# A change to a kernel

A Trainium2 kernel in raw Bass. Each change is traced through the code before it is run; then its result is given, and at the end why.

## The inputs

From the reference program:

~~~python
kernel_name = 'mk_decoder_preln_d2_seqx_r8_962f89'
~~~

The reference program's inputs, by name, type and shape:

~~~text
x: float32 [16, 64, 128]
ctx_1024: float32 [16, 64, 128]
mask_Bx1x1xS2_fk0: float32 [16, 1, 1, 64]
L0_attn_Wq: float32 [128, 128]
L0_attn_Wk: float32 [32, 128]
L0_attn_Wv: float32 [32, 128]
L0_attn_Wp: float32 [128, 128]
L0_attn_q_gain: float32 [16]
L0_xattn_Wq: float32 [128, 128]
L0_xattn_bq: float32 [128]
L0_xattn_Wk: float32 [128, 128]
L0_xattn_bk: float32 [128]
L0_xattn_Wv: float32 [128, 128]
L0_xattn_bv: float32 [128]
L0_xattn_Wo: float32 [128, 128]
L0_xattn_bo: float32 [128]
L0_ffn_gate_w: float32 [128, 8]
L0_ffn_w1: float32 [8, 128, 512]
L0_ffn_w2: float32 [8, 512, 128]
L0_ffn_w3: float32 [8, 128, 512]
L1_attn_Wqk_w: float32 [256, 128]
L1_attn_Wqk_b: float32 [256]
L1_attn_Wv_w: float32 [128, 128]
L1_attn_Wv_b: float32 [128]
L1_attn_Wn_w: float32 [16, 128]
L1_attn_Wn_b: float32 [16]
L1_attn_Wo_w: float32 [128, 128]
L1_attn_Wo_b: float32 [128]
L1_ffn_w1: float32 [128, 512]
L1_ffn_b1: float32 [512]
L1_ffn_w2: float32 [512, 128]
L1_ffn_b2: float32 [128]
~~~

## The kernel

This version passes the check below. Parts that the changes do not touch are left out, as marked.

~~~python
from contextlib import ExitStack
import numpy as np
import concourse.bass as bass
from concourse import mybir
F32 = mybir.dt.float32
BF16 = mybir.dt.bfloat16
I32 = mybir.dt.int32
ALU = mybir.AluOpType
ACT = mybir.ActivationFunctionType
X = mybir.AxisListType.X
P = 128
D = 128
BATCH, SEQ = 16, 64
NT = BATCH * SEQ // P
NQ = NT // 2
H, HD, NG, NR = 16, 8, 4, 4
E, F, FC = 8, 512, 4
# ... lines 18 to 20 left out
GRID256 = 1.5 * 2.0 ** 15
# ... lines 22 to 29 left out
DEEP = 3
# ... lines 31 to 35 left out
UNITS_OF = [(2 * n * P + E * (P - 1)) // P for n in SIZE]
UNITS = sum(UNITS_OF)
UNIT = [(g, j) for g in range(NGRP) for j in range(UNITS_OF[g])]
# ... lines 39 to 45 stand in the diff
    'X': -100, 'Y': 300, 'add': 100, 'again': -30, 'best': -10, 'bias': -30, 'blend0': -10, 'blend1': -30,
    'down': -300, 'exps': 10, 'front': -10, 'gT': -100, 'gTin': -300, 'gadd': -300, 'gains': -100, 'gate': 100,
    'gelu0': -100, 'gelu1': 300, 'gnorm': 30, 'got': 30, 'gpow': 300, 'gstats': 100, 'gu': -30, 'h': 300,
    'ha1': 100, 'home': -30, 'kept': 100, 'lgcopy': 300, 'logits': 300, 'maxT': 30, 'mix': -100, 'mults': -100,
    'near': -10, 'nexp': -300, 'nodes0': 300, 'nodes1': -30, 'norm': 30, 'pT': -10, 'pTin': 30, 'pad': 100,
# ... lines 51 to 57 stand in the diff
    'zout': -100, 'zpow': 300,}
LANDING = {'scat': 3.0, 'gath': 2.8, 'W': 5.0, 'X': 2.6, 'Y': 4.2}
AHEAD = 3
LATENCY = {"tensor": 0.26, "scalar": 0.12, "vector": 0.08, "pool": 0.06, "sp": 0.05}
WARM = 0.18
# ... lines 63 to 68 stand in the diff
    st = {}
    def add(name, i, engine, cost, after, bank=None, emptied_by=()):
        st[name, i] = (engine, cost, [a for a in after if a and a[1] >= 0], bank, emptied_by)
    where = {j: n for n, j in enumerate(JOBS)}
    a_jobs, d_jobs = ([n for n, (L, _) in enumerate(JOBS) if L == k] for k in "AD")
    for n, (L, t) in enumerate(JOBS):
        def before(name, n=n):
            return name, n - DEEP
        A, masked = L == "A", L != "D"
        k = a_jobs.index(n) if A else 0
        x_from = {"A": None, "B": ("update", where["A", t]), "D": ("comb", t)}[L]
# ... lines 80 to 107 stand in the diff
            add("qadd", n, "vector", 0.45, [("maxT", n)])
            add("again", n, "tensor", 1.56 if A else 1.05, [("qadd", n)], "FU", [("exps", n)])
            add("exps", n, "scalar", 1.07, [("again", n), before("values")])
        add("values", n, "tensor", 1.92, [("exps" if masked else "shift", n), L == "D" and ("add", n), A and ("qkvout", n),
# ... lines 112 to 126 stand in the diff
    add("gains", 0, "vector", 0.75, [])
    add("params", 0, "vector", 0.2, [("front", a_jobs[2])])
# ... lines 129 to 135 left out
        add("tnT", i, "tensor", 0.22, [("tn", i)], "Mp", [("tnin", i)])
# ... lines 137 to 175 left out
    for p in range(NQ):
# ... lines 177 to 191 left out
        for k in range(2):
            add(f"zh{k}", p, "tensor", 0.8, [("zTin", p), k == 1 and ("zh0", p)], ("Qp", "Mp")[k], [(f"ha{k}", p)])
# ... lines 194 to 202 stand in the diff
            turn_of[name, i] = name, last[name]
        last[name] = i
    for s in st:
        st[s][2][:] = [a for a in st[s][2] if a in st]
    return st, turn_of
def plan():
    st, turn_of = stages()
    followers, path = {}, {}
    for s, (_, _, after, _, _) in st.items():
# ... lines 212 to 226 left out
    missing = {s: len(st[s][2]) for s in st}
    for s in st:
# ... lines 229 to 235 stand in the diff
            empties.setdefault(r, []).append(s)
    def banks(s):
        return ("FU0", "FU1") if st[s][3] == "FU" else (st[s][3],)
    events = [(t, 1, ()) for t in free_at.values()]
    while events:
        now = min(e[0] for e in events)
# ... lines 242 to 254 left out
        for e in engines:
            can = [s for s in ready[e] if not any(full.get(k) for k in banks(s)) and turn_of.get(s) not in waiting] if free_at[e] <= now else []
            if e == "tensor" and not can and free_at[e] <= now and any(ev[2] for ev in events):
# ... lines 258 to 266 left out
                fill_at = now + PACE
                events.append((free_at[e], 1, ()))
            if can:
                s = max(can, key=lambda c: (urgency[c], c))
                ready[e].remove(s)
                order[e].append(s)
                waiting.discard(s)
# ... lines 274 to 280 stand in the diff
def build(nc, d, out):
    ctx = ExitStack()
    with ctx:
        def sb(name, shape, dt=F32):
            return ctx.enter_context(nc.sbuf_tensor(name, shape, dt))
        def sem(name):
            return ctx.enter_context(nc.semaphore(name))
        def carve(tensor):
            at = [0]
            def take(*shape):
# ... lines 291 to 301 left out
        ident, emask = const(P), const(4)
# ... lines 303 to 307 left out
        param = carve(params_a)
        w_qkv, w_p, gain = param(192), param(D), param(20)
        params = sb("params", [P, d["params"].shape[1]])
        param = carve(params)
        w_out, b_out = {}, {}
        w_q, w_k, w_v, b_q, b_k, b_v = {}, {}, {}, {}, {}, {}
        for L, n in (("B", D), ("D", D + H)):
            w_q[L], w_k[L], w_v[L], w_out[L] = param(2 * P), param(2 * P), param(n), param(D)
# ... lines 316 to 321 stand in the diff
        ones = sb("ones", [P, P])
        ones_b = sb("ones_b", [P, P], BF16)
# ... lines 324 to 328 left out
        alphas = sb("alphas", [P, 4])
        inv_alphas = sb("inv_alphas", [P, 4])
        alpha20 = sb("alpha20", [P, 20])
        cgain, sgain = sb("cgain", [P, 20, HD]), sb("sgain", [P, 20, HD])
        e20, ginv = sb("e20", [P, 20]), sb("ginv", [P, 4, 1])
        mask_row = sb("mask_row", [1, NT * P + P])
        shared = sb("keyT", [P, 8 * NT * P])
        keyT = shared[:, :].rearrange("p (c e n) -> p c e n", c=2, e=4)
        textv = sb("textv", [P, NT, H, AUG])
        stats = sb("stats", [P, NT, 6])
        mv = sb("mv", [P, NT, 2])
        powed = sb("powed", [P, 2, NT])
        rstd = sb("rstd", [P, NT])
# ... lines 342 to 344 left out
        small = sb("small", [P, 4])
        xn = sb("xn", [P, DEEP, D])
        xint = sb("xint", [P, DEEP, D])
        gam = sb("gam", [P, 4, 1])
        xnT = sb("xnT", [P, DEEP, P])
        xintT = sb("xintT", [P, DEEP, P], BF16)
        qkv = sb("qkv", [P, 2, 160])
        vn = sb("vn", [P, DEEP, D + H])
# ... lines 353 to 360 stand in the diff
        vtok = sb("vtok", [P, 4, NG, AUG])
        qT = sb("qT", [P, DEEP, 2, P])
        keys = sb("keys", [P, DEEP, 2, 4, P])
        pT = sb("pT", [P, DEEP, H, 64])
        rden = sb("rden", [P, H])
# ... lines 366 to 372 stand in the diff
        xall = sb("xall", [P, NT, D])
        xallT = sb("xallT", [P, 2, 2, P])
        xg = sb("xg", [P, WB, D])
# ... lines 376 to 397 left out
        mult = by_group("mult", lambda n, _: [P, 2, n], shared=False)
# ... lines 399 to 414 left out
        fo = sb("fo", [P, 2 * D])
# ... lines 416 to 418 left out
        Sp = ctx.enter_context(nc.psum_tensor("Sp", [P, 1024], F32))
        FU = ctx.enter_context(nc.psum_tensor("FU", [P, 2, 512], F32))
        Qp = ctx.enter_context(nc.psum_tensor("Qp", [P, 512], F32))
        Op = ctx.enter_context(nc.psum_tensor("Op", [P, 512], F32))
        Mp = ctx.enter_context(nc.psum_tensor("Mp", [P, 512], F32))
        AC = ctx.enter_context(nc.psum_tensor("AC", [P, 512], F32))
        dma_x, dma_text, dma_const, dma_param_a, dma_param = (sem(n) for n in (
            "x_loaded", "text_loaded", "consts_loaded", "params_a_loaded", "params_loaded"))
        w_loaded, xg_loaded, y_stored = ([sem(f"{n}{i}") for i in range(WB)] for n in ("w_loaded", "xg_loaded", "y_stored"))
# ... lines 428 to 433 left out
        tsum_ready, tnorm_ready, tn_ready = sem("tsum_ready"), sem("tnorm_ready"), sem("tn_ready")
        mask_loaded, tk_mm, tk_in, tv_mm, tv_in = (sem(n) for n in ("mask_loaded", "tk_mm", "tk_in", "tv_mm", "tv_in"))
# ... lines 436 to 442 stand in the diff
        Z = {n: sem("Z_" + n) for n in "b1_ready var_ready rstd_ready xn_ready xT_mm xT_in h_mm h_in node_ready f_ready gelu_ready out_mm fin".split()}
        Z["hq_ready"] = [sem(f"Z_hq_ready{k}") for k in range(2)]
# ... lines 445 to 447 left out
        def nth(n, kinds):
            return sum(k in kinds for k in kind[:n])
# ... lines 450 to 454 left out
        def _(sp):
            sp.dma_start(params_a[:, :], d["params_a"]).then_inc(dma_param_a, 16)
            sp.dma_start(text[:, :, :], d["ctx"].rearrange("(t p) n -> p t n", p=P)).then_inc(dma_text, 16)
            sp.dma_start(params[:, :], d["params"]).then_inc(dma_param, 16)
            sp.dma_start(mask_row[:, :], d["mask"]).then_inc(mask_loaded, 16)
# ... lines 460 to 483 left out
            pieces = dict(W=weights_in, X=rows_in, Y=rows_out)
# ... lines 485 to 492 left out
        def _(pool):
# ... lines 494 to 518 left out
                nc.gpsimd.tensor_tensor(x[:, t, :], x[:, t, :], b_out[kind[n]], ALU.add).then_inc(S["biased"], 1)
# ... lines 520 to 556 left out
            pieces = dict(h=unit_h, bias=add_out_bias, scat=scatter, gath=gather, rstd=rstd_one, rms=rms_power, tnorm=text_norms, prstd=rstd_experts, gpow=powers_match,
# ... lines 558 to 561 left out
        def _(pe):
            mm, tr = nc.tensor.matmul, nc.tensor.transpose
            reader = {}
            def fill(bank, *readers):
                for r in reader.get(bank, ()):
                    pe.wait_ge(*r)
                reader[bank] = readers
# ... lines 569 to 574 left out
            def gate_up(v):
                u, half = divmod(v, 2)
# ... lines 577 to 618 left out
            def project(n):
                L, b = kind[n], n % DEEP
                pe.wait_ge(S["xT_in"], n + 1)
                if L == "A":
                    if n == 0:
                        pe.wait_ge(tern_ready, 1)
                    fill("Mp", (S["qkv_in"], nth(n, "A") + 1))
                    mm(Mp[:, 0:192], xintT[:, b, :], tern[:, 0:192], start=True, stop=True).then_inc(S["proj_mm"], 1)
                    return
                fill("Qp", (S["took"], n + 1))
                pe.wait_ge(dma_param, 16)
# ... lines 630 to 652 stand in the diff
                pe.wait_ge(text_in, i + 1)
                pe.wait_ge(dma_param, 16)
# ... lines 655 to 657 left out
            def turn(n):
                b = n % DEEP
                fill("Qp", (S["took"], n + 1))
                pe.wait_ge(S["rotated"], nth(n, "A") + 1)
# ... lines 662 to 695 left out
            def scores(n):
                L = kind[n]
                fill("Sp", (S["shifted"], n + 1))
# ... lines 699 to 706 stand in the diff
                i = nth(n, "AB")
                fill("Mp", (S["q_shifted"], i + 1))
# ... lines 709 to 712 left out
            def scores_again(n):
# ... lines 714 to 719 left out
                by_key(n, FU, kind[n] != "A").then_inc(S["again_mm"], 1)
            def values(n):
# ... lines 722 to 803 left out
            def turn_last(p):
                pe.wait_ge(Z["xn_ready"], p + 1)
                turn_two(Qp, "Qp", xz, Z["xT_mm"], (Z["xT_in"], p + 1))
            def hidden(k):
                def piece(p):
                    bank, name = ((Qp, "Qp"), (Mp, "Mp"))[k]
                    fill(name, (Z["h_in"], 2 * p + k + 1))
                    pe.wait_ge(Z["xT_in"], p + 1)
# ... lines 812 to 815 left out
                    ins.then_inc(Z["h_mm"], 1)
                return piece
            def last_out(p):
                fill("Mp", (Z["fin"], p + 1))
                for k in range(2):
                    pe.wait_ge(Z["hq_ready"][k], p + 1)
# ... lines 822 to 828 stand in the diff
                        "Op": Op[:, 0:384], "Sp": Sp[:, 0:384]}[SPARE[k]]
                fill(SPARE[k])
                mm(bank, identb[:, :], causal_b[:, :].unsqueeze(1).to_broadcast([P, 6, 64]), start=True, stop=True)
            pieces = dict(keep_warm=keep_warm, xT=turn_x, proj=project, turn=turn, scores=scores, maxT=turn_max,
# ... lines 833 to 839 left out
        def _(act):
            act.dma_start(x[:, :, :], d["x"].rearrange("(t p) n -> p t n", p=P)).then_inc(dma_x, 16)
            act.dma_start(consts[:, :], d["consts"]).then_inc(dma_const, 16)
            def copy(o, i):
                return nc.scalar.activation(o, i, ACT.Copy)
            def copy_two(o, bank):
                return copy(o.rearrange("p t n -> p (t n)"), bank[:, 0:256])
            def unit_out(u):
# ... lines 848 to 851 left out
                copy(uu[:, u % NB, :], FU[:, u % 2, 256:512]).then_inc(C["u_in"], 1)
            def x_turned(n):
                b = n % DEEP
                act.wait_ge(S["xT_mm"], n + 1)
                if n >= DEEP:
# ... lines 857 to 862 stand in the diff
            def qkv_out(n):
                i = nth(n, "A")
                act.wait_ge(S["proj_mm"], n + 1)
                if i >= 2:
# ... lines 867 to 874 stand in the diff
                i = nth(n, "D")
                act.wait_ge(S["added"], i + 1)
                if i >= 4:
                    act.wait_ge(S["normed"], [m for m in range(n) if kind[m] == "D"][i - 4] + 1)
                nc.scalar.activation(nexp[:, i % 4, :], vn[:, n % DEEP, D:D + H], ACT.Exp, scale=-1.0).then_inc(S["n_in"], 1)
            def take(n):
                L, b = kind[n], n % DEEP
                if L == "A":
                    act.wait_ge(S["turn_mm"], nth(n, "A") + 1)
                else:
                    act.wait_ge(S["proj_mm"], n + 1)
                if n >= DEEP:
                    act.wait_ge(S["scores_mm"], n - DEEP + 1)
                    act.wait_ge(S["again_mm"], nth(n - DEEP + 1, "AB"))
                if L == "A":
# ... lines 890 to 892 left out
                    ins.then_inc(S["took"], 1)
                    return
# ... lines 895 to 910 stand in the diff
                i = nth(n, "AB")
                act.wait_ge(S["again_mm"], i + 1)
                if n >= DEEP:
                    act.wait_ge(S["pv_mm"], n - DEEP + 1)
                nc.scalar.activation(pT[:, n % DEEP, :, :].rearrange("p h q -> p (h q)"), FU[:, :, :].rearrange("p c n -> p (c n)"),
                                     ACT.Exp, scale=SCALE).then_inc(S["exps_ready"], 1)
            def y_turned(n):
                b = n % DEEP
                act.wait_ge(S["yT_mm"], n + 1)
                if n >= DEEP:
                    act.wait_ge(S["out_mm"], n - DEEP + 1)
                if kind[n] == "A":
                    nc.scalar.activation(yintT[:, b, :], AC[:, 0:P], ACT.Copy, bias=-MAGIC).then_inc(S["yT_in"], 1)
                else:
                    copy(yT[:, b, :], (AC if OUT_BANK[kind[n]] == "AC" else Op)[:, 0:P]).then_inc(S["yT_in"], 1)
# ... lines 926 to 985 left out
            pieces = dict(xTin=x_turned, qkvout=qkv_out, take=take, exps=exps, nexp=decay, tkin=text_keys_in,
                          yTin=y_turned,
                          textin=text_turned, tnin=tnorm_turned, pTin=quarter_turned, zexp=route_exps,
# ... lines 989 to 993 left out
        def _(dve):
            v = nc.vector
            count = [0]
            def link(ins):
                count[0] += 1
                ins.then_inc(step, 1)
                dve.wait_ge(step, count[0])
            def moments(tiles):
# ... lines 1002 to 1006 left out
                link(ins)
                tt = slice(tiles[0], tiles[-1] + 1)
# ... lines 1009 to 1018 stand in the diff
            for i, (a, b) in enumerate(parts):
                v.tensor_reduce(wabs[:, i:i + 1], w_qkv[:, a:b], X, ALU.add, apply_absolute_value=True)\
                    .then_inc(wabs_ready, 1)
            v.tensor_reduce(wabs[:, 3:4], w_p, X, ALU.add, apply_absolute_value=True).then_inc(wabs_ready, 1)
            def job_stats(n):
                L, t = kind[n], tile[n]
                if L == "B":
                    dve.wait_ge(S["x_updated"], job("A", t) + 1)
                if L == "D":
                    dve.wait_ge(C["x_updated"], t + 1)
# ... lines 1029 to 1050 left out
            def ternary(_):
                for i, (a, b) in enumerate(parts + ((192, 320),)):
                    src = w_qkv[:, a:b] if i < 3 else w_p
# ... lines 1054 to 1056 left out
                v.tensor_scalar(tern[:, :], tq[:, :], MAGIC, None, ALU.subtract).then_inc(tern_ready, 1)
            def gains(_):
# ... lines 1059 to 1066 left out
            def front(n):
                L, t, b = kind[n], tile[n], n % DEEP
                dve.wait_ge(S["rstd_ready"], n + 1)
                if n >= DEEP:
                    dve.wait_ge(S["xT_mm"], n - DEEP + 1)
                if L == "A":
# ... lines 1073 to 1080 stand in the diff
            def rotate_a(n):
                i = nth(n, "A")
                b = i % 2
                dve.wait_ge(S["qkv_in"], i + 1)
                if i:
                    dve.wait_ge(S["rms_ready"], i)
# ... lines 1087 to 1112 stand in the diff
                    dve.wait_ge(S["pv_mm"], n - DEEP + 1)
                    if kind[n - DEEP] == "D":
                        dve.wait_ge(S["n_in"], nth(n - DEEP + 1, "D"))
                v.tensor_tensor(vn[:, n % DEEP, :], Mp[:, 0:D + H], b_v["D"], ALU.add).then_inc(S["added"], 1)
# ... lines 1117 to 1121 left out
            def shift(n):
                dve.wait_ge(S["scores_mm"], n + 1)
                sc = Sp[:, :].rearrange("p (h k) -> p h k", h=H)
                if kind[n] == "D":
                    if n >= DEEP:
                        dve.wait_ge(S["pv_mm"], n - DEEP + 1)
# ... lines 1128 to 1137 left out
            def shift_queries(n):
# ... lines 1139 to 1143 left out
            def norm(n):
                L, b = kind[n], n % DEEP
                dve.wait_ge(S["pv_mm"], n + 1)
                if n >= DEEP:
                    dve.wait_ge(S["yT_mm"], n - DEEP + 1)
                if L == "D":
                    j = nth(n, "D")
                    dve.wait_ge(S["n_in"], j + 1)
                    v.tensor_tensor(y[:, b, :, :], Op[:, 0:D].rearrange("p (h c) -> p h c", c=HD),
                                    nexp[:, j % 4, :].unsqueeze(2).to_broadcast([P, H, HD]), ALU.mult).then_inc(S["normed"], 1)
                    return
                o = Op[:, 0:OW].rearrange("p (h c) -> p h c", c=AUG)
                if n:
                    dve.wait_ge(S["normed"], n)
                link(v.reciprocal(rden[:, :], o[:, :, HD]))
                v.tensor_tensor(y[:, b, :, :], o[:, :, 0:HD], rden[:, :].unsqueeze(2).to_broadcast([P, H, HD]), ALU.mult)\
                    .then_inc(S["normed"], 1)
            def quantise_y(n):
                i, b = nth(n, "A"), n % DEEP
# ... lines 1163 to 1176 stand in the diff
                    v.tensor_tensor(x[:, t, :], x[:, t, :], (AC if OUT_BANK[L] == "AC" else Op)[:, 0:D], ALU.add)\
                        .then_inc(S["x_updated"], 1)
            def two(t0):
                return x[:, t0:t0 + 2, :].rearrange("p t n -> p (t n)")
# ... lines 1181 to 1210 left out
            def table(g):
# ... lines 1212 to 1283 left out
            def nodes(p, k):
# ... lines 1285 to 1289 left out
                v.tensor_scalar(n_, f, MAGIC, MAGIC, ALU.add, ALU.subtract).then_inc(Z["node_ready"], 1)
                dve.wait_ge(Z["node_ready"], 2 * p + k + 1)
                v.scalar_tensor_tensor(f, f, 0.5, n_, ALU.add, ALU.subtract).then_inc(Z["f_ready"], 1)
            def blend(p, k):
                a, b = g0[:, k, :], g1[:, k, :]
                if p:
                    dve.wait_ge(Z["out_mm"], p)
                dve.wait_ge(Z["gelu_ready"], 2 * p + k + 1)
                dve.wait_ge(Z["f_ready"], 2 * p + k + 1)
# ... lines 1299 to 1301 left out
                v.tensor_scalar(hq[:, 2 * k:2 * k + 2, :].rearrange("p c n -> p (c n)"), b, GRID256, GRID256,
                                ALU.add, ALU.subtract).then_inc(Z["hq_ready"][k], 1)
            def finish(p):
# ... lines 1305 to 1314 stand in the diff
                link(v.reciprocal(norms[:, :], norms[:, :]))
            def with_params(_):
                dve.wait_ge(dma_param, 16)
                v.tensor_scalar(b1x[:, :], f_b1, FIX / 64, None, ALU.mult).then_inc(Z["b1_ready"], 1)
# ... lines 1319 to 1324 left out
            def experts_stats(q):
                dve.wait_ge(S["x_updated"], max(job("B", 2 * q), job("B", 2 * q + 1)) + 1)
# ... lines 1327 to 1342 left out
            def match_norm(p):
# ... lines 1344 to 1349 left out
                if p:
                    dve.wait_ge(Z["xT_mm"], p)
# ... lines 1352 to 1356 left out
            def add_rows(p):
                dve.wait_ge(G["got_mm"], p + 1)
                v.tensor_tensor(two(2 * p), two(2 * p), Op[:, 0:256], ALU.add).then_inc(G["x_updated"], 1)
                dve.wait_ge(G["x_updated"], p + 1)
                moments([2 * p, 2 * p + 1]).then_inc(Z["var_ready"], 1)
            def last_norm(p):
                dve.wait_ge(Z["rstd_ready"], p + 1)
                dve.wait_ge(G["xT_mm"], p + 1)
# ... lines 1365 to 1371 stand in the diff
                          home=home_slots, near=near, kept=keep, tern=ternary, gains=gains, tsum=text_sums, mults=mults, gate=gate, comb=combine, gstats=match_stats, gnorm=match_norm,
                          best=best_row, gadd=add_rows, znorm=last_norm, nodes0=lambda p: nodes(p, 0),
                          nodes1=lambda p: nodes(p, 1), blend0=lambda p: blend(p, 0), blend1=lambda p: blend(p, 1),
                          finish=finish)
            for stage, i in order["vector"]:
                pieces[stage](i)
def layout(a):
# ... lines 1379 to 1384 left out
    def slots(m, fill=0.0):
# ... lines 1386 to 1388 left out
    def wide(v, n=P):
        return np.broadcast_to(np.asarray(v, f).reshape(1, -1), (n, np.asarray(v).size))
    eye = np.eye(P, dtype=f)
    at = np.arange(P) % 64
    emask = (np.arange(P)[:, None] // 16 % 4 == np.arange(4)).astype(f)
    keep = np.arange(64)[None, :] <= at[:, None]
    keepT = at[:, None] <= np.arange(64)[None, :]
    inv = f(1.0) / np.power(f(10000.0), np.arange(0, HD, 2, dtype=f) / f(HD)).astype(f)
# ... lines 1397 to 1409 left out
    def column(b, ones=None):
        o = slots(b.reshape(1, -1)).reshape(H, 16)
        if ones:
            o[:, ones[0]] = ones[1]
        return o.reshape(2, P).T
    def split(c):
        return np.stack([np.where(emask[:, e:e + 1] > 0, c, f(0)) for e in range(4)], 2)
    params = [slots(a[n + "Wq"]), slots(a[n + "Wk"]), a[n + "Wv"], a[n + "Wo"]]
    params += [column(a[n + "bq"], (HD, 1.0)), split(column(a[n + "bk"], (AUG, -1.0))), wide(a[n + "bv"]), wide(a[n + "bo"])]
    wqk, bqk = a["L1_attn_Wqk_w"], a["L1_attn_Wqk_b"]
# ... lines 1420 to 1426 stand in the diff
    return {
        "mask": np.concatenate([aug, a["mask_Bx1x1xS2_fk0"].reshape(-1)])[None].astype(f),
# ... lines 1429 to 1449 left out
~~~

## The check

Each version is built for the chip and then run in the instruction-level simulator with its race detector on. The run must end, and the outputs must be finite and agree with the reference within bounds. A version can fail by a data race, a semaphore race, a deadlock, NaN or inf, wrong values, a read of memory that it has not written, or a refusal by the build. The simulator fills memory that was never written with NaN and refuses most reads of bytes that still belong to an earlier tile.

## Change 1, to the kernel above

~~~diff
--- before.py
+++ after.py
@@ -39,7 +39,7 @@
 UNITS_END = [sum(UNITS_OF[:g + 1]) for g in range(NGRP)]
 HALVES = UNITS * 2
 WROW = 3 * F
-WB = 3
+WB = 4
 JOBS = [(j[0], int(j[1])) for j in (
     "A0 A1 A3 A2 A4 B0 B1 B3 B2 A7 A6 A5 B4 B7 B6 B5 D0 D1 D3 D2 D4 D5 D6 D7").split()]
 URGENCY = {
@@ -51,7 +51,7 @@
     'pickT': -10, 'pickin': -300, 'pnorm': 30, 'projv': 300, 'prstd': 10, 'pstats': -30, 'qkvout': 100,
     'rank': 30, 'rms': -100, 'rotA': 100, 'rotB': 10, 'route': -10, 'rstd': 10, 'scat': 10, 'scores': 300,
     'shift': -10, 'sim': 300, 'slots': 10, 'stats': -30, 'table': -100, 'take': -100, 'tern': 10, 'text': 100,
-    'textin': -300, 'tk': 300, 'tkin': -300, 'tn': -300, 'tnT': -300, 'tnin': -30, 'tnorm': 30, 'tnorm2': -300,
+    'textin': -300, 'tk': 300, 'rotM': 10, 'keyd': 100, 'tkin': -300, 'tn': -300, 'tnT': -300, 'tnin': -30, 'tnorm': 30, 'tnorm2': -300,
     'tp0': 30, 'tp1': 10, 'tpin0': -10, 'tpin1': 10, 'turn': -10, 'tv': -300, 'tvin': 10, 'uo': -30,
     'update': 30, 'values': -300, 'xT': 30, 'xTin': -30, 'xgT': -10, 'xgTin': -100, 'yT': 10, 'yTin': 10,
     'yq': -100, 'ysave': -300, 'zT': -30, 'zTin': 300, 'zexp': 10, 'zh0': 10, 'zh1': 300, 'znorm': -100,
@@ -63,6 +63,8 @@
 PACE = 0.42
 REST = 1.5
 SPARE = ("FU0", "FU1", "AC", "Qp", "Mp", "Op", "Sp")
+RELOAD = 1.3
+TABLE = {"exps": 0, "nexp": 0, "zexp": 0, "uo": 0, "gelu0": 1, "gelu1": 1}
 START = {"vector": 10.3, "scalar": 6.0, "tensor": 9.3, "pool": 8.0, "sp": 14.0}
 OUT_BANK = {"A": "AC", "B": "AC", "D": "Op"}
 def stages():
@@ -80,28 +82,31 @@
         if n >= AHEAD:
             add("stats", n, "vector", 0.71, [x_from])
         add("rstd", n, "pool", 0.57, [("stats", n)])
-        add("front", n, "vector", 1.68 if A else 0.38, [("rstd", n), before("xT"), k >= 4 and ("rotB", a_jobs[k - 4])])
+        add("front", n, "vector", 1.3 if A else 0.38, [("rstd", n), before("xT"), k >= 4 and ("rotB", a_jobs[k - 4])])
         add("xT", n, "tensor", 0.1, [("front", n), before("proj"), before("projv")], "Mp", [("xTin", n)])
-        add("xTin", n, "scalar", 0.32, [("xT", n), before("proj"), before("projv")])
+        add("xTin", n, "scalar", 0.52 if A else 0.32, [("xT", n), before("proj"), before("projv")])
         filled = n > 0 and ("turn" if JOBS[n - 1][0] == "A" else "proj", n - 1)
         if A:
             add("proj", n, "tensor", 0.1, [("xTin", n), ("tern", 0), k >= 4 and ("values", a_jobs[k - 4])], "Mp", [("qkvout", n)])
             add("qkvout", n, "scalar", 0.72, [("proj", n), k >= 2 and ("rotB", a_jobs[k - 2])])
             add("rotA", n, "vector", 0.57, [("qkvout", n)])
             add("rms", n, "pool", 3.58, [("rotA", n)])
-            add("rotB", n, "vector", 1.43, [("rms", n), ("gains", 0), k >= 2 and ("turn", a_jobs[k - 2])])
+            add("rotM", n, "vector", 1.02, [("qkvout", n), ("gains", 0), k >= 2 and ("rotB", a_jobs[k - 2])])
+            add("rotB", n, "vector", 0.56, [("rms", n), ("rotM", n), k >= 2 and ("turn", a_jobs[k - 2])])
             add("turn", n, "tensor", 0.35, [("rotB", n), filled], "Qp", [("take", n)])
         else:
             add("bias", n, "pool", 0.45, [("front", n), ("params", 0)])
-            add("proj", n, "tensor", 0.45 if L == "B" else 0.9, [("xTin", n), filled], "Qp", [("take", n)])
+            add("proj", n, "tensor", 0.45 if L == "B" else 0.68, [("xTin", n), filled], "Qp", [("take", n)])
         if L == "D":
-            add("projv", n, "tensor", 0.22, [("proj", n), before("values")], "Mp", [("add", n)])
+            add("projv", n, "tensor", 0.42, [("proj", n), before("values"), before("scores")], "Mp", [("add", n), ("keyd", n)])
             add("add", n, "vector", 0.34, [("projv", n)])
             add("nexp", n, "scalar", 0.3, [("add", n), d_jobs.index(n) >= 4 and ("norm", d_jobs[d_jobs.index(n) - 4])])
-        add("take", n, "scalar", {"A": 1.45, "B": 0.66, "D": 3.46}[L],
+        add("take", n, "scalar", {"A": 1.45, "B": 0.66, "D": 1.95}[L],
             [("turn" if A else "proj", n), before("scores"), before("again")])
+        if L == "D":
+            add("keyd", n, "vector", 0.75, [("projv", n), before("scores")])
         add("scores", n, "tensor", {"A": 1.34, "B": 0.8, "D": 1.05}[L],
-            [("take", n), L == "B" and ("tkin", 2 * (t // 4)), L == "B" and ("tkin", 2 * (t // 4) + 1)], "Sp", [("shift", n)])
+            [("take", n), ("keyd", n), *((L == "B" and ("tkin", 4 * (t // 4) + j)) for j in range(4))], "Sp", [("shift", n)])
         add("shift", n, "vector", 1.33 if masked else 1.25, [("scores", n), before("values"), before("maxT")])
         if masked:
             add("maxT", n, "tensor", 0.22, [("shift", n)], "Mp", [("qadd", n)])
@@ -112,15 +117,16 @@
                                           L == "B" and ("tvin", t // 2), before("yT")], "Op", [("norm", n)])
         add("norm", n, "vector", 0.33 if L == "D" else 0.62, [("values", n), before("yT"), L == "D" and ("nexp", n)])
         if A:
-            add("yq", n, "vector", 1.06, [("norm", n)])
+            add("yq", n, "vector", 1.12, [("norm", n)])
         ob = OUT_BANK[L]
         add("yT", n, "tensor", 0.1, [("yq" if A else "norm", n), before("out")], ob, [("yTin", n)])
         add("yTin", n, "scalar", 0.32, [("yT", n), before("out")])
         add("out", n, "tensor", 0.1 if A else 0.22, [("yTin", n)], ob, [("update", n)])
-        add("update", n, "vector", 0.58 if A else 0.33, [("out", n), ("bias", n)])
+        add("update", n, "vector", 0.36 if A else 0.33, [("out", n), ("bias", n)])
     for i in range(4):
-        add("tk", i, "tensor", 1.6, [("textin", i // 2 * 2), ("textin", i // 2 * 2 + 1), ("params", 0)], f"FU{i % 2}", [("tkin", i)])
-        add("tkin", i, "scalar", 2.84, [("tk", i)])
+        add("tk", i, "tensor", 1.6, [("textin", i // 2 * 2), ("textin", i // 2 * 2 + 1), ("params", 0)], "AC", [("tkin", 2 * i), ("tkin", 2 * i + 1)])
+        for j in range(2):
+            add("tkin", 2 * i + j, "scalar", 1.44, [("tk", i)])
         add("tv", i, "tensor", 0.45, [("textin", i), ("params", 0)], "Mp", [("tvin", i)])
         add("tvin", i, "vector", 0.45, [("tv", i)])
     add("tern", 0, "vector", 1.6, [])
@@ -194,9 +200,9 @@
             add(f"ha{k}", p, "scalar", 0.88, [(f"zh{k}", p), (f"nodes{k}", p - 1), *((("again", n) for n in range(len(JOBS))) if p == 0 else ()), k == 1 and ("ha0", p)])
             add(f"nodes{k}", p, "vector", 1.6, [(f"ha{k}", p), (f"blend{k}", p - 1), ("nodes0", p) if k else ("nodes1", p - 1)])
             add(f"blend{k}", p, "vector", 2.5, [(f"gelu{k}", p), ("zout", p - 1)])
-            add(f"gelu{k}", p, "scalar", (1.9, 1.25)[k], [(f"nodes{k}", p), (f"blend{k}", p - 1), ("gelu0", p) if k else ("gelu1", p - 1)])
-        add("zout", p, "tensor", 1.85, [("blend0", p), ("blend1", p)], "Mp", [("finish", p)])
-        add("finish", p, "vector", 1.2, [("zout", p)])
+            add(f"gelu{k}", p, "scalar", 1.27, [(f"nodes{k}", p), (f"blend{k}", p - 1), ("gelu0", p) if k else ("gelu1", p - 1)])
+        add("zout", p, "tensor", 2.1, [("blend0", p), ("blend1", p)], "Mp", [("finish", p)])
+        add("finish", p, "vector", 0.9, [("zout", p)])
     last, turn_of = {}, {}
     for name, i in sorted(st):
         if name in last:
@@ -229,7 +235,7 @@
         if not missing[s]:
             ready[st[s][0]].append(s)
     free_at = dict(START)
-    full, freed, empties, fill_at = {}, {}, {}, 0.0
+    full, freed, empties, fill_at, table = {}, {}, {}, 0.0, 0
     waiting = set(turn_of.values()) | set(turn_of)
     for s, (_, _, _, bank, emptied_by) in st.items():
         for r in emptied_by:
@@ -274,7 +280,9 @@
                 if st[s][3]:
                     for bank in banks(s):
                         full[bank] = len(st[s][4])
-                free_at[e] = now + st[s][1]
+                reload = e == "scalar" and TABLE.get(s[0], table) != table
+                table = TABLE.get(s[0], table) if e == "scalar" else table
+                free_at[e] = now + st[s][1] + RELOAD * reload
                 events += [(free_at[e], 1, ()), (free_at[e] + LATENCY[e] + LANDING.get(s[0], 0.0), 0, s)]
     assert sum(s in st for o in order.values() for s in o) == len(st)
     return order
@@ -316,6 +324,7 @@
             b_q[L], b_k[L], b_v[L], b_out[L] = param(2), param(2, 4), param(n), param(D)
         gate_w = param(E)
         f_w1, f_b1, f_w2, f_b2 = param(F), param(FC), param(FC, D), param(D)
+        bk_upper = param(1)
         wbuf = sb("wbuf", [P, WB, WROW])
         identb = sb("identb", [P, P], BF16)
         causal_b, causalT_b = sb("causal_b", [P, 64], BF16), sb("causalT_b", [P, 64], BF16)
@@ -353,8 +362,8 @@
         sq = sb("sq", [P, 2, 20, HD])
         rr = sb("rr", [P, 20])
         rms = sb("rms", [P, 2, 2, 20])
-        e_of = sb("e_of", [P, 4, 20])
-        qn, m1, m2 = (sb(n, [P, 20, HD]) for n in ("qn", "m1", "m2"))
+        m1, m2 = (sb(n, [P, 20, HD]) for n in ("m1", "m2"))
+        turned = sb("turned", [P, 2, 20, HD])
         gav = sb("gav", [P, 4, 1])
         qkpad = sb("qkpad", [P, 2, 24, 16])
         mpad = sb("mpad", [P, 2, H, 16])
@@ -366,7 +375,7 @@
         nexp = sb("nexp", [P, 4, H])
         y = sb("y", [P, DEEP, H, HD])
         yint = sb("yint", [P, DEEP, D])
-        ygam = sb("ygam", [P, DEEP, 1])
+        ygam, yscale = sb("ygam", [P, DEEP, 1]), sb("yscale", [P, DEEP, 1])
         yT = sb("yT", [P, DEEP, P])
         yintT = sb("yintT", [P, DEEP, P], BF16)
         qt = sb("qt", [P, D])
@@ -436,7 +445,7 @@
         text_mm, text_in, tn_mm, tn_in = sem("text_mm"), sem("text_in"), sem("tn_mm"), sem("tn_in")
         S = {n: sem("S_" + n) for n in (
             "var_ready rstd_ready xn_ready xT_mm xT_in proj_mm projv_mm turn_mm took scores_mm shifted maxT_mm q_shifted again_mm "
-            "exps_ready pv_mm normed quantised yT_mm yT_in out_mm x_updated biased qkv_in rms_ready rms_in rotated added n_in").split()}
+            "exps_ready pv_mm normed quantised yT_mm yT_in out_mm x_updated biased qkv_in rms_ready rms_in rotated added n_in gav_ready mixed keyed").split()}
         C = {n: sem("C_" + n) for n in "var_ready rstd_ready xn_ready xT_mm xT_in logits_mm lg_in hot_ready rank_mm rank_took slot_ready "
              "tab_ready home_ready z_ready zexp_ready mult_ready xgT_mm xgT_in gu_mm u_in gated h_ready down_mm y_saved x_updated".split()}
         G = {n: sem("G_" + n) for n in "var_ready powers_ready xn_ready xT_mm xT_in sim_mm pick_ready pickT_mm pickT_in got_mm x_updated".split()}
@@ -630,23 +639,22 @@
                 for c in range(2):
                     ins = mm(Qp[:, c * P:c * P + P], w_q[L][:, c * P:c * P + P], xnT[:, b, :], start=True, stop=True)
                 if L == "D":
-                    for c in range(2):
-                        ins = mm(Qp[:, 256 + c * P:256 + c * P + P], w_k[L][:, c * P:c * P + P], xnT[:, b, :],
-                                 start=True, stop=True)
+                    ins = mm(Qp[:, 256:384], w_k[L][:, 0:P], xnT[:, b, :], start=True, stop=True)
                 ins.then_inc(S["proj_mm"], 1)
             def project_values(n):
-                fill("Mp", (S["added"], nth(n, "D") + 1))
+                fill("Mp", (S["added"], nth(n, "D") + 1), (S["keyed"], nth(n, "D") + 1))
                 pe.wait_ge(S["xT_in"], n + 1)
+                mm(Mp[:, 256:384], w_k["D"][:, P:2 * P], xnT[:, n % DEEP, :], start=True, stop=True)
                 mm(Mp[:, 0:D + H], xnT[:, n % DEEP, :], w_v["D"], start=True, stop=True).then_inc(S["projv_mm"], 1)
             def text_keys(i):
                 half, c = divmod(i, 2)
-                fill(f"FU{c}", (tk_in, i + 1))
+                fill("AC", (tk_in, 2 * i + 2))
                 pe.wait_ge(text_in, 2 * half + 2)
                 pe.wait_ge(dma_param, 16)
                 pe.wait_ge(mask_loaded, 16)
-                mm(FU[:, c, :], w_k["B"][:, c * P:c * P + P],
+                mm(AC[:, :], w_k["B"][:, c * P:c * P + P],
                    textT[:, 4 * half:4 * half + 4, :].rearrange("p t n -> p (t n)"), start=True, stop=False)
-                mm(FU[:, c, :], mask_row[0:1, 0:P], mask_row[0:1, P + 512 * half:P + 512 * half + 512], start=False, stop=True)\
+                mm(AC[:, :], mask_row[0:1, 0:P], mask_row[0:1, P + 512 * half:P + 512 * half + 512], start=False, stop=True)\
                     .then_inc(tk_mm, 1)
             def text_values(i):
                 fill("Mp", (tv_in, i + 1))
@@ -699,8 +707,10 @@
                 if L == "A":
                     masked_out(Sp2, causal_b)
                 pe.wait_ge(S["took"], n + 1)
+                if L == "D":
+                    pe.wait_ge(S["keyed"], nth(n, "D") + 1)
                 if L == "B":
-                    pe.wait_ge(tk_in, 2 * (tile[n] // 4) + 2)
+                    pe.wait_ge(tk_in, 4 * (tile[n] // 4) + 4)
                 ins = by_key(n, Sp2, True) if L == "D" else by_query(n, L != "A")
                 ins.then_inc(S["scores_mm"], 1)
             def turn_max(n):
@@ -822,7 +832,8 @@
                 for i in range(2):
                     for c in range(FC):
                         ins = mm(Mp[:, P * i:P * i + P], hq[:, c, P * i:P * i + P], f_w2[:, c, :],
-                                 start=(c == 0), stop=(c == FC - 1))
+                                 start=(c == 0), stop=False)
+                    ins = mm(Mp[:, P * i:P * i + P], ones[0:1, :], f_b2[0:1, :], start=False, stop=True)
                 ins.then_inc(Z["out_mm"], 1)
             def keep_warm(k):
                 bank = {"FU0": FU[:, 0, 0:384], "FU1": FU[:, 1, 0:384], "AC": AC[:, 0:384], "Qp": Qp[:, 0:384], "Mp": Mp[:, 0:384],
@@ -857,6 +868,8 @@
                     act.wait_ge(S["proj_mm"], n - DEEP + 1)
                     act.wait_ge(S["projv_mm"], nth(n - DEEP + 1, "D"))
                 if kind[n] == "A":
+                    i = nth(n, "A") % 4
+                    nc.scalar.activation(gav[:, i, :], gam[:, i, :], ACT.Copy, scale=alphas[:, 2:3]).then_inc(S["gav_ready"], 1)
                     nc.scalar.activation(xintT[:, b, :], Mp[:, 0:P], ACT.Copy, bias=-MAGIC).then_inc(S["xT_in"], 1)
                 else:
                     copy(xnT[:, b, :], Mp[:, 0:P]).then_inc(S["xT_in"], 1)
@@ -867,8 +880,9 @@
                     act.wait_ge(S["rotated"], i - 1)
                 if i >= 4:
                     act.wait_ge(S["pv_mm"], [m for m in range(n) if kind[m] == "A"][i - 4] + 1)
-                nc.scalar.activation(sq[:, i % 2, :, :].rearrange("p s c -> p (s c)"), Mp[:, 0:160], ACT.Square)
-                copy(qkv[:, i % 2, :], Mp[:, 0:160])
+                act.wait_ge(S["gav_ready"], i + 1)
+                nc.scalar.activation(sq[:, i % 2, :, :].rearrange("p s c -> p (s c)"), Mp[:, 0:160], ACT.Square, scale=gam[:, i % 4, :])
+                nc.scalar.activation(qkv[:, i % 2, :], Mp[:, 0:160], ACT.Copy, scale=gam[:, i % 4, :])
                 nc.scalar.activation(vtok[:, i % 4, :, 0:HD], Mp[:, 160:192].rearrange("p (g c) -> p g c", c=HD), ACT.Copy,
                                      scale=gav[:, i % 4, :]).then_inc(S["qkv_in"], 1)
             def decay(n):
@@ -895,16 +909,15 @@
                 for c in range(2):
                     ins = nc.scalar.activation(qT[:, b, c, :], Qp[:, c * P:c * P + P], ACT.Identity, bias=b_q[L][:, c:c + 1])
                 if L == "D":
-                    for c in range(2):
-                        for e in range(4):
-                            ins = nc.scalar.activation(keys[:, b, c, e, :], Qp[:, 256 + c * P:256 + c * P + P], ACT.Identity,
-                                                       bias=b_k[L][:, c, e:e + 1], scale=emask[:, e:e + 1])
+                    for e in range(4):
+                        ins = nc.scalar.activation(keys[:, b, 0, e, :], Qp[:, 256:384], ACT.Identity,
+                                                   bias=b_k[L][:, 0, e:e + 1], scale=emask[:, e:e + 1])
                 ins.then_inc(S["took"], 1)
-            def text_keys_in(i):
-                half, c = divmod(i, 2)
-                act.wait_ge(tk_mm, i + 1)
-                for e in range(4):
-                    ins = nc.scalar.activation(keyT[:, c, e, 512 * half:512 * half + 512], FU[:, c, :], ACT.Identity,
+            def text_keys_in(j):
+                half, c = divmod(j // 2, 2)
+                act.wait_ge(tk_mm, j // 2 + 1)
+                for e in (2 * (j % 2), 2 * (j % 2) + 1):
+                    ins = nc.scalar.activation(keyT[:, c, e, 512 * half:512 * half + 512], AC[:, :], ACT.Identity,
                                                bias=b_k["B"][:, c, e:e + 1], scale=emask[:, e:e + 1])
                 ins.then_inc(tk_in, 1)
             def exps(n):
@@ -1009,10 +1022,12 @@
                 return v.tensor_scalar(powed[:, 0, tt], mv[:, tt, 1], LN_EPS, None, ALU.add)
             def normalise(o, t):
                 return v.tensor_scalar(o, x[:, t, :], mv[:, t, 0:1], rstd[:, t:t + 1], ALU.subtract, ALU.mult)
-            def quantise(src, g, inv, o):
+            def quantise(src, g, inv, o, scaled=None):
                 link(v.tensor_reduce(small[:, 0:1], src, X, ALU.max, apply_absolute_value=True))
                 link(v.tensor_scalar(g, small[:, 0:1], 1e-8, 1.0 / 127.0, ALU.max, ALU.mult))
                 link(v.reciprocal(inv, g))
+                if scaled is not None:
+                    v.tensor_tensor(scaled, g, alphas[:, 3:4], ALU.mult)
                 return v.tensor_scalar(o, src, inv, MAGIC, ALU.mult, ALU.add)
             dve.wait_ge(dma_param_a, 16)
             parts = ((0, 128), (128, 160), (160, 192))
@@ -1073,8 +1088,6 @@
                     link(normalise(xn[:, b, :], t))
                     i = nth(n, "A") % 4
                     ins = quantise(xn[:, b, :], gam[:, i, :], ginv[:, i, :], xint[:, b, :])
-                    v.tensor_tensor(gav[:, i, :], gam[:, i, :], alphas[:, 2:3], ALU.mult)
-                    ins = v.tensor_scalar(e_of[:, i, :], e20[:, :], ginv[:, i, :], ginv[:, i, :], ALU.mult, ALU.mult)
                     ins.then_inc(S["xn_ready"], 1)
                 else:
                     normalise(xn[:, b, :], t).then_inc(S["xn_ready"], 1)
@@ -1087,26 +1100,40 @@
                 if i >= 2:
                     dve.wait_ge(S["rms_in"], i - 1)
                 link(v.tensor_reduce(rr[:, :], sq[:, b, :, :], X, ALU.add))
-                v.scalar_tensor_tensor(rms[:, b, 0, :], rr[:, :], 1.0 / HD, e_of[:, i % 4, :], ALU.mult, ALU.add)\
+                v.scalar_tensor_tensor(rms[:, b, 0, :], rr[:, :], 1.0 / HD, e20[:, :], ALU.mult, ALU.add)\
                     .then_inc(S["rms_ready"], 1)
+            def rotate_m(n):
+                i = nth(n, "A")
+                b = i % 2
+                dve.wait_ge(S["qkv_in"], i + 1)
+                if i:
+                    dve.wait_ge(S["mixed"], i)
+                if i >= 2:
+                    dve.wait_ge(S["rotated"], i - 1)
+                qk = qkv[:, b, :].rearrange("p (s c) -> p s c", c=HD)
+                v.tensor_tensor(m1[:, :, :], qk, cgain[:, :, :], ALU.mult)
+                swapped = qk.rearrange("p s (u c) -> p s u c", u=2)[:, :, ::-1, :]
+                link(v.tensor_tensor(m2[:, :, :].rearrange("p s (u c) -> p s u c", u=2), swapped,
+                                     sgain[:, :, :].rearrange("p s (u c) -> p s u c", u=2), ALU.mult))
+                v.tensor_tensor(turned[:, b, :, :], m1[:, :, :], m2[:, :, :], ALU.add).then_inc(S["mixed"], 1)
             def rotate_b(n):
                 i = nth(n, "A")
                 b = i % 2
                 dve.wait_ge(S["rms_in"], i + 1)
-                if i:
-                    dve.wait_ge(S["rotated"], i)
-                qk = qkv[:, b, :].rearrange("p (s c) -> p s c", c=HD)
-                link(v.tensor_tensor(qn[:, :, :], qk, rms[:, b, 1, :].unsqueeze(2).to_broadcast([P, 20, HD]), ALU.mult))
+                dve.wait_ge(S["mixed"], i + 1)
                 if i >= 2:
                     dve.wait_ge(S["turn_mm"], i - 1)
-                v.tensor_tensor(m1[:, :, :], qn[:, :, :], cgain[:, :, :], ALU.mult)
-                swapped = qn[:, :, :].rearrange("p s (u c) -> p s u c", u=2)[:, :, ::-1, :]
-                link(v.tensor_tensor(m2[:, :, :].rearrange("p s (u c) -> p s u c", u=2), swapped,
-                                     sgain[:, :, :].rearrange("p s (u c) -> p s u c", u=2), ALU.mult))
-                v.tensor_tensor(qkpad[:, b, 0:16, 0:HD], m1[:, 0:16, :], m2[:, 0:16, :], ALU.add)
+                inverse = rms[:, b, 1, :].unsqueeze(2)
+                v.tensor_tensor(qkpad[:, b, 0:16, 0:HD], turned[:, b, 0:16, :], inverse[:, 0:16, :].to_broadcast([P, 16, HD]), ALU.mult)
                 v.tensor_tensor(qkpad[:, b, 16:24, 0:HD].rearrange("p (u g) c -> p u g c", u=2),
-                                m1[:, 16:20, :].unsqueeze(1).to_broadcast([P, 2, NG, HD]),
-                                m2[:, 16:20, :].unsqueeze(1).to_broadcast([P, 2, NG, HD]), ALU.add).then_inc(S["rotated"], 1)
+                                turned[:, b, 16:20, :].unsqueeze(1).to_broadcast([P, 2, NG, HD]),
+                                inverse[:, 16:20, :].unsqueeze(1).to_broadcast([P, 2, NG, HD]), ALU.mult).then_inc(S["rotated"], 1)
+            def upper_keys(n):
+                dve.wait_ge(S["projv_mm"], nth(n, "D") + 1)
+                if n >= DEEP:
+                    dve.wait_ge(S["scores_mm"], n - DEEP + 1)
+                v.scalar_tensor_tensor(keys[:, n % DEEP, 1, :, :], Mp[:, 256:384].unsqueeze(1).to_broadcast([P, 4, P]), bk_upper,
+                                       emask.unsqueeze(2).to_broadcast([P, 4, P]), ALU.add, ALU.mult).then_inc(S["keyed"], 1)
             def add_bias(n):
                 dve.wait_ge(S["projv_mm"], nth(n, "D") + 1)
                 if n >= DEEP:
@@ -1163,14 +1190,13 @@
                 dve.wait_ge(S["normed"], n + 1)
                 if i:
                     dve.wait_ge(S["quantised"], i)
-                quantise(y[:, b, :, :].rearrange("p h c -> p (h c)"), ygam[:, b, :], small[:, 1:2], yint[:, b, :])\
+                quantise(y[:, b, :, :].rearrange("p h c -> p (h c)"), ygam[:, b, :], small[:, 1:2], yint[:, b, :], yscale[:, b, :])\
                     .then_inc(S["quantised"], 1)
             def update(n):
                 L, t, b = kind[n], tile[n], n % DEEP
                 dve.wait_ge(S["out_mm"], n + 1)
                 if L == "A":
-                    link(v.tensor_tensor(small[:, 3:4], ygam[:, b, :], alphas[:, 3:4], ALU.mult))
-                    v.scalar_tensor_tensor(x[:, t, :], AC[:, 0:D], small[:, 3:4], x[:, t, :], ALU.mult, ALU.add)\
+                    v.scalar_tensor_tensor(x[:, t, :], AC[:, 0:D], yscale[:, b, :], x[:, t, :], ALU.mult, ALU.add)\
                         .then_inc(S["x_updated"], 1)
                 else:
                     dve.wait_ge(S["biased"], nth(n, "BD") + 1)
@@ -1305,10 +1331,8 @@
                 dve.wait_ge(Z["out_mm"], p + 1)
                 if p:
                     dve.wait_ge(Z["fin"], p)
-                link(v.tensor_tensor(fo[:, :].rearrange("p (t n) -> p t n", t=2), Mp[:, 0:256].rearrange("p (t n) -> p t n", t=2),
-                                     f_b2.unsqueeze(1).to_broadcast([P, 2, D]), ALU.add))
-                link(v.tensor_scalar(fo[:, :], fo[:, :], GRID256, None, ALU.add))
-                v.scalar_tensor_tensor(two(2 * p), fo[:, :], GRID256, two(2 * p), ALU.subtract, ALU.add).then_inc(Z["fin"], 1)
+                link(v.tensor_scalar(fo[:, :], Mp[:, 0:256], GRID256, GRID256, ALU.add, ALU.subtract))
+                v.tensor_tensor(two(2 * p), two(2 * p), fo[:, :], ALU.add).then_inc(Z["fin"], 1)
             def text_inverse(_):
                 dve.wait_ge(tnorm_ready, 1)
                 link(v.tensor_scalar(norms[:, :], norms[:, :], 1e-12, None, ALU.max))
@@ -1365,7 +1389,7 @@
                 for i in range(2):
                     ins = normalise(xz[:, i, :], 2 * p + i)
                 ins.then_inc(Z["xn_ready"], 1)
-            pieces = dict(stats=job_stats, front=front, rotA=rotate_a, rotB=rotate_b, add=add_bias, shift=shift, qadd=shift_queries,
+            pieces = dict(stats=job_stats, front=front, rotA=rotate_a, rotM=rotate_m, rotB=rotate_b, add=add_bias, keyd=upper_keys, shift=shift, qadd=shift_queries,
                           tvin=text_values_in,
                           norm=norm, update=update, tnorm2=text_inverse, params=with_params,
                           tn=text_normalised, pstats=experts_stats, pnorm=experts_norm, lgcopy=logits_out, route=route, slots=slots, table=table, yq=quantise_y,
@@ -1420,7 +1444,7 @@
     params += [slots(wqk[:D].T), slots(wqk[D:].T), a["L1_attn_Wv_w"].T, a["L1_attn_Wn_w"].T, a["L1_attn_Wo_w"].T]
     params += [column(bqk[:D]), split(column(bqk[D:])), wide(a["L1_attn_Wv_b"]), wide(a["L1_attn_Wn_b"]), wide(a["L1_attn_Wo_b"])]
     params += [a["L0_ffn_gate_w"], a["L1_ffn_w1"],
-               a["L1_ffn_b1"].reshape(FC, P).T, a["L1_ffn_w2"].reshape(FC, P, D).transpose(1, 0, 2), wide(a["L1_ffn_b2"])]
+               a["L1_ffn_b1"].reshape(FC, P).T, a["L1_ffn_w2"].reshape(FC, P, D).transpose(1, 0, 2), wide(a["L1_ffn_b2"]), column(bqk[D:])[:, 1:2]]
     def side_by_side(parts):
         return np.ascontiguousarray(np.concatenate([np.asarray(i).reshape(P, -1) for i in parts], 1).astype(f, copy=False))
     aug = np.where(np.arange(P) % 16 == HD, f(-1e9 / np.float64(SCALE)), f(0))
~~~

### Trace

1. Hunks in order.
- `WB` 3 to 4: `wbuf`, `xg`, `ys`, three semaphore lists grow.
- `URGENCY` gains `rotM`, `keyd`; `RELOAD`, `TABLE` and new costs alter the planned order on every engine.
- `stages`: new `rotM`, `keyd`; `projv` holds `Mp` until `add` and `keyd`; `tk` moves from `FU` to `AC`; `tkin` becomes 8 pieces.
- `bk_upper = param(1)` with one more column in `layout`.
- `e_of`, `qn` go; `turned`, `yscale` come; semaphores `gav_ready`, `mixed`, `keyed`.
- PE: upper D keys go to `Mp[:, 256:384]`; text keys to `AC`; `last_out` adds a bias matmul from `ones`, `f_b2`.
- ScalarE: `gav` is written in `x_turned`; `qkv_out` scales by `gam`; `take` writes only `keys[:, b, 0]`.
- VectorE: `quantise` writes `scaled`; `front` loses two instructions; `rotate_m`, `upper_keys` new; `update`, `finish` shortened.

2. Space and semaphores. `wbuf` grows 1536 x 4 = 6144 bytes, `xg` and `ys` 512 each, `turned` 1280, `yscale` 12, `params` 4; `qn` 640 and `e_of` 320 go. Net about 7 KiB per partition. Many allocations are left out, so the total cannot be formed. Six semaphores are added to about 125, against the 256 on the core, of which some are reserved.

3. `tk_in` counts. Tile 0 to 3 waits for 4 = pieces j 0..3 (half 0, both c). Tiles 4 to 7 wait for 8. `fill("AC", (tk_in, 2*i+2))` records 2, 4, 6, 8, the last reader of each fill. Piece j waits `tk_mm >= j//2+1`. The plan keeps `full["AC"]` above 0 until both pieces run. These agree.

4. `gam` readers. `x_turned` reads `gam[:, i]` after `xT_mm >= n+1`, which follows `xn_ready`, carried by the last `quantise` instruction, behind the `link` on `g`. Overwrite of slot i by A job k+4: `front` has only `xT_mm` waits in code. The plan puts it after `("rotB", a_jobs[k-4])` on VectorE, which waits `mixed`, whose producer waited `qkv_in >= i+1`. `qkv_in` is on the third activation of `qkv_out`; the two `gam` readers precede it in ScalarE's strict FIFO. That chain orders the reuse.

5. `alphas` gains two new readers: ScalarE in `x_turned` (`alphas[:, 2:3]`) and `quantise`. ScalarE's only new ordering is through `xT_mm`, hence through `front`'s VectorE instructions. The writer of `alphas` is left out. If it lies in the VectorE prologue, the links in `front` order it before `xn_ready`; the printed lines do not settle this.

6. `gav`. Write then `gav_ready`; `qkv_out` waits `gav_ready >= i+1`. Overwrite for k+4 follows `front` of k+4, which by step 4 follows `qkv_in` of k, the reader of `gav` itself. Closed by that increment.

7. Removed lines of `front`. `xn_ready` moves back to the `xint` write, the value the PE needs. Value check: the old form computed q/sqrt(mean(q²) + e·ginv²). The new form computes gq/sqrt(g²mean(q²) + e), the same quantity. `e20` was already read earlier, in `front`; `rotate_a` comes later.

8. `rotate_m`. `m1`, `m2` overwrite for i waits `mixed >= i`, the add of i-1. `link` after the `m2` write precedes the add. `turned[:, b]` overwrite waits `rotated >= i-1`. `qkv[:, b]` overwrite in `qkv_out` waits `rotated >= i-1`, which follows `mixed`. `rotate_b` drops `rotated >= i`, which guarded `qn`, `m1`, `m2`, none of which it touches now. Rotation is linear within a head, so applying `rms` afterwards gives the same value. Trips i = 0, 1, 2, 7 give waits (none), (1), (2, 1), (7, 6), all met by earlier stages in the plan.

9. `Mp` in `project_values`. Two `start=True` matmuls write columns 256:384 and 0:144 of one bank; the second clears bits, not data, and nothing accumulates. Both readers, `add_bias` and `upper_keys`, are on VectorE and wait `projv_mm`, on the later matmul; matmuls complete in order. The next fill waits `added` and `keyed`. `upper_keys` has one PSUM tensor input, a pointer scalar and an SBUF broadcast, which is legal. `keys[:, b, 1]` overwrite waits `scores_mm >= n-2`. For D0 (n = 16, slot 1) the prior job on the slot is n = 13, B7; for D1, n = 14 is B6; neither A. The last A on slot 1 is n = 10, on slot 2 n = 11, on slot 0 n = 9, whose `again` is ordered on the PE before later `scores`? A7 `again` precedes its `values`, and `take` of n = 12 waits `again_mm` of n = 9, before `scores` 12 and 15. The same chain covers the other slots. Value: (k + b)·mask equals k·mask + split(b).

10. `yscale`. In `quantise_y` the order is: links, `scaled` write (no increment), then the `yint` write with `quantised`. `update` reads `yscale` after `out_mm`, which descends from `quantised`; the write precedes that instruction on the in-order queue. Overwrite at n+3: `quantise_y` waits `normed >= n+1` only. `update` of n-3 reads `yscale[:, b]` after `out_mm`. The old code had the same exposure through `ygam`, but is `update(n-3)` planned ahead of `yq(n)`? Stage `yq` lists only `("norm", n)`, and `norm` lists `before("yT")`. No printed edge forces it; it depends on the new plan order, which cannot be run by hand. A wrong order would give wrong scales. This stays possible, not certain.

11. `last_out`. For i = 0: four matmuls into columns 0:128, start on c = 0, then the bias matmul with `stop=True`; i = 1 starts only afterwards, so its bit clearing hits a finished group. The bias matmul has K = 1, M = 128: `ones[0:1, :]` as stationary, `f_b2[0:1, :]`, a row of `wide`, as moving; the `mask_row` matmul has this form. Sum: h·w2 + b2, then add and subtract `GRID256`, as before up to rounding. `ones` writer is left out; it is an early constant. Row tile question: the K = 1 matmul directly follows full-array matmuls into the same bank. The Trainium skill, PSUM — Partial Sum Buffer, names a collision for different row tiles of one tiling mode; both start at row 0, so they share rows.

12. `finish`. `fo` overwrite waits `fin >= p`; `fin` now fires after the `Mp` read through `link`. The PE refill waits `fin`. Consistent.

13. Plan changes. The reordering may expose orderings the code never waited on, such as step 10 or the `WB` ring, whose lines are left out. The plan edges for new stages match the waits written, so no cycle shows: `keyd` needs `projv` and `scores(n-3)`, both listed.

14. Weighing. No certain fault appears on the printed lines. Possible ones, in order met: SBUF overflow from 7 KiB more (build), ScalarE's new read of `alphas` (race), order-dependent reuse of `yscale`. The riskiest new access traced is `upper_keys` reading `Mp[:, 256:384]`, closed by `fill("Mp", (S["added"], ...), (S["keyed"], ...))` and the `projv_mm` wait. The version is expected to pass, with moderate confidence.

Verdict before the run: it passes the check (chance of passing: 62 in 100).

### Result

The version passed the check.

## Why change 1 passed

A near version failed with a data race:

~~~text
PsumBankConflict: PSUM bank conflict (core 0): DVE READ(Qp) and the earlier Activation READ(Qp) both use PSUM bank 4, partitions 0-31, and nothing orders them: the earlier instruction is Activation instruction #285 and engine DVE is only synchronized with Activation instructions through #282.
Prior Instruction I-5919 : ACT Activation wait:S[S_again_mm]>=14 out=[dt.float32@qT_set+256:[[768, 128], [1, 128]]] in=[dt.float32@Qp_set:[[512, 128], [1, 128]], dt.float32@params_set+1818:[[3265, 128], [1, 1]], 1, 0] func=ActivationFunctionType.Identity 
[cut]
~~~

From that version to this one (the hunks that bear on the fault; 2 others are left out):

~~~diff
--- before.py
+++ after.py
@@ -635,19 +635,15 @@
                     mm(Mp[:, 0:192], xintT[:, b, :], tern[:, 0:192], start=True, stop=True).then_inc(S["proj_mm"], 1)
                     return
-                if L == "D":
-                    fill("Qp", (S["took"], n + 1), (S["keyed"], nth(n, "D") + 1))
-                else:
-                    fill("Qp", (S["took"], n + 1))
+                fill("Qp", (S["took"], n + 1))
                 pe.wait_ge(dma_param, 16)
                 for c in range(2):
                     ins = mm(Qp[:, c * P:c * P + P], w_q[L][:, c * P:c * P + P], xnT[:, b, :], start=True, stop=True)
                 if L == "D":
-                    for c in range(2):
-                        ins = mm(Qp[:, 256 + c * P:256 + c * P + P], w_k[L][:, c * P:c * P + P], xnT[:, b, :],
-                                 start=True, stop=True)
+                    ins = mm(Qp[:, 256:384], w_k[L][:, 0:P], xnT[:, b, :], start=True, stop=True)
                 ins.then_inc(S["proj_mm"], 1)
             def project_values(n):
-                fill("Mp", (S["added"], nth(n, "D") + 1))
+                fill("Mp", (S["added"], nth(n, "D") + 1), (S["keyed"], nth(n, "D") + 1))
                 pe.wait_ge(S["xT_in"], n + 1)
+                mm(Mp[:, 256:384], w_k["D"][:, P:2 * P], xnT[:, n % DEEP, :], start=True, stop=True)
                 mm(Mp[:, 0:D + H], xnT[:, n % DEEP, :], w_v["D"], start=True, stop=True).then_inc(S["projv_mm"], 1)
             def text_keys(i):
@@ -1134,8 +1130,8 @@
                                 inverse[:, 16:20, :].unsqueeze(1).to_broadcast([P, 2, NG, HD]), ALU.mult).then_inc(S["rotated"], 1)
             def upper_keys(n):
-                dve.wait_ge(S["proj_mm"], n + 1)
+                dve.wait_ge(S["projv_mm"], nth(n, "D") + 1)
                 if n >= DEEP:
                     dve.wait_ge(S["scores_mm"], n - DEEP + 1)
-                v.scalar_tensor_tensor(keys[:, n % DEEP, 1, :, :], Qp[:, 384:512].unsqueeze(1).to_broadcast([P, 4, P]), bk_upper,
+                v.scalar_tensor_tensor(keys[:, n % DEEP, 1, :, :], Mp[:, 256:384].unsqueeze(1).to_broadcast([P, 4, P]), bk_upper,
                                        emask.unsqueeze(2).to_broadcast([P, 4, P]), ALU.add, ALU.mult).then_inc(S["keyed"], 1)
             def add_bias(n):
~~~

The most fragile place is the split of the D-job keys between ScalarE and VectorE. Two engines may not touch one PSUM bank and quadrant at once, even when both only read, and even at disjoint columns. The Trainium skill, PSUM — Partial Sum Buffer, states this rule, and the message enforces it.

In the near version `upper_keys` read `Qp[:, 384:512]` after `dve.wait_ge(S["proj_mm"], n + 1)`. ScalarE's `take` read `Qp` behind the same `proj_mm` count. `Qp` is 512 fp32, one bank. The two-reader `fill("Qp", ...)` held back only the PE's refill, not one reader against the other. The message names I-5919, which writes `qT_set+256` behind `S_again_mm>=14`. That is `take` of n = 16 (slot 1, `nth(14, "AB")` = 14). Its DVE partner is likely `upper_keys` of that job. In the kernel before the change, ScalarE alone read these `Qp` columns.

This version computes the upper keys with `mm(Mp[:, 256:384], w_k["D"][:, P:2 * P], ...)`. `Qp` is left to `take`, and both readers of that `Mp` fill, `add_bias` and `upper_keys`, sit on VectorE's queue. They wait `projv_mm`, carried by the later matmul, and `fill("Mp", (S["added"], ...), (S["keyed"], ...))` holds the next refill. The chip: not run.

The trace in hindsight. Step 9 decided it: "Both readers, `add_bias` and `upper_keys`, are on VectorE". It never stated the read-against-read bank rule, and step 14 credited only the `fill` and the `projv_mm` wait.

These two statements are false. Step 4, "`front` has only `xT_mm` waits in code": it also waits `rstd_ready >= n + 1`. Step 10, "waits `normed >= n+1` only": it also waits `quantised >= i` when i > 0. Neither changes a conclusion.

Steps 2, 5, 11 and 13 rested on left-out lines: allocations, the `alphas` and `ones` writers, the `WB` ring. The pass settles the space, the `alphas` read and the `yscale` reuse in the simulator for this planned order.

To carry over. When part of a PSUM evacuation moves from ScalarE to VectorE, list the engines that read each bank between two fills. Two engines on one bank and quadrant need a wait between them or separate banks, even for reads of disjoint columns.
